# A change to a kernel

A Trainium2 kernel in raw Bass. Each change is traced through the code before it is run; then its result is given, and at the end why.

## The inputs

From the reference program:

~~~python
kernel_name = 'mk_early_fusion_d1_tok_img768_r4_4321bd'
~~~

The reference program's inputs, by name, type and shape:

~~~text
x: float32 [4, 3, 64, 64]
txt: float32 [4, 128, 192]
L0_tok_conv_w: float32 [192, 3, 4, 4]
L0_tok_conv_b: float32 [192]
L0_tok_k_w: float32 [96, 192]
L0_tok_k_b: float32 [96]
L0_tok_v_w: float32 [96, 192]
L0_tok_v_b: float32 [96]
L0_tok_q_w: float32 [96, 192]
L0_tok_q_b: float32 [96]
L0_tok_proj_w: float32 [192, 96]
L0_tok_proj_b: float32 [192]
L0_attn_Wqkv: float32 [192, 576]
L0_attn_bqkv: float32 [576]
L0_attn_Wb1: float32 [192, 128]
L0_attn_Wb2: float32 [128, 60]
L0_attn_temperature: float32 [1]
L0_attn_Wproj: float32 [192, 192]
L0_attn_bproj: float32 [192]
L0_attn_ln_w: float32 [192]
L0_attn_ln_b: float32 [192]
L0_attn_mn_w: float32 [16]
L0_attn_mn_b: float32 [16]
L0_ffn_router_w: float32 [8, 192]
L0_ffn_w1: float32 [8, 512, 192]
L0_ffn_w2: float32 [8, 192, 512]
~~~

## The kernel

This version passes the check below. Parts that the changes do not touch are left out, as marked.

~~~python
from contextlib import ExitStack
from math import log, prod
import concourse.bass as bass
from concourse import mybir
ALU = mybir.AluOpType
ACT = mybir.ActivationFunctionType
F32 = mybir.dt.float32
F16 = mybir.dt.float16
I32 = mybir.dt.int32
U32 = mybir.dt.uint32
AX_X = mybir.AxisListType.X
P = 128
B = 4
NI = 256
D = 192
DC = D // 2
KD = 96
NP1 = 3 * 4 * 4 + 1
CT = 3
T = B * CT
IT = NI // P
H = 12
DH = D // H
SLOT = 4 * DH
# ... lines 25 to 27 left out
VS = 64.0
FS = 16.0
VE = DH + 1
# ... lines 31 to 40 left out
WIN = STEP + LAG
# ... lines 42 to 51 left out
EPS = 1e-5
PI = 3.141592653589793
RSQRT_MAGIC = float(0x5F3759DF)
NO_TOKEN = 100000.0
def build(nc, A, x2_dram, y_dram, out):
    with ExitStack() as ctx:
# ... lines 58 to 78 left out
        (o,) = parts_of("first_place", (P, 2, CT * H * DH))
        o = o.rearrange("p b (h e) -> p b h e", e=DH)
        (bias_half,) = parts_of("first_place", (1, 3 * D))
        bias_half = bias_half.bitcast(F16).rearrange("p (v n) -> p v n", v=2)
        bq, pr = parts_of("second_place", (1, 3 * D), (P, T, 4 * H))
# ... lines 84 to 87 left out
        osq, x2T, keep, ls, ex, pb, tmp, selsum, tot, inc = parts_of(
            "third_place", (P, CT * H, DH), (DC, CT, 2 * P), (P, E, T), (P, T, E), (P, T, E), (P, T, E), (P, T, E), (P, T, E), (P, E, T), (P, E, T))
# ... lines 90 to 95 left out
        before = sb("before", [P, P])
# ... lines 97 to 113 left out
        prob = early[:, 0:2 * IT * NI].rearrange("p (b n m) -> p b n m", b=2, n=IT)
        probT = early[:, 2 * IT * NI:4 * IT * NI].rearrange("p (b n m) -> p b n m", b=2, n=IT)
        vs = early[:, 4 * IT * NI:4 * IT * NI + B * IT * D].rearrange("p (t d) -> p t d", d=D)
        nmax = sb("nmax", [P, B * IT])
        nbias = sb("nbias", [P, B * IT])
        rsum = sb("rsum", [P, B * IT])
        rinv = sb("rinv", [P, B * IT])
# ... lines 121 to 130 left out
        htemp = sb("htemp", [P, 1])
        stat = sb("stat", [P, T, 6])
        mv = sb("mv", [P, T, 2])
        nwt = sb("nwt", [P, 6, CT * H])
        r1 = sb("r1", [P, T])
        r12 = sb("r12", [P, T])
        nmr = sb("nmr", [P, T])
        sh = sb("sh", [P, T])
        xT = sb("xT", [P, 2, 3, P], F16)
        qk = sb("qk", [P, T, 2 * H, 4, DH], F16)
        ga = sb("ga", [P, T, 2 * H])
        gb = sb("gb", [P, T, 2 * H])
        gc = sb("gc", [P, T, H])
        gd = sb("gd", [P, T, H])
        gate1 = sb("gate1", [P, T, H])
        v32 = sb("v32", [P, T * H, DH])
# ... lines 147 to 150 left out
        osum = sb("osum", [P, CT * H])
# ... lines 152 to 165 left out
        cnti = sb("cnti", [P, E], I32)
        slot = sb("slot", [P, 2, T])
        sloti = sb("sloti", [P, 3, 2 * T], I32)
# ... lines 169 to 184 left out
        packi = sb("packi", [1, len(WINDOWS), 2], I32)
        expert = sb("expert", [1, len(WINDOWS)], I32)
        imp = sb("imp", [P, E])
        gate = sb("gate", [P, 2, T])
# ... lines 189 to 210 left out
        s_step = sem("step")
# ... lines 212 to 223 left out
        s_himg_ready = sem("himg_ready")
# ... lines 225 to 244 left out
        s_pr_ready = sem("pr_ready")
        s_ga_ready = sem("ga_ready")
        s_dph_ready = sem("dph_ready")
        s_sin_ready = sem("sin_ready")
        s_cos_ready = sem("cos_ready")
        s_int_ready = sem("int_ready")
        s_gate_tanh = sem("gate_tanh")
# ... lines 252 to 267 left out
        s_o_ready = sem("o_ready")
        s_osq_ready = sem("osq_ready")
        s_ohat_ready = sem("ohat_ready")
# ... lines 271 to 313 left out
        PT, XT = T - CT, T - 2 * CT
# ... lines 315 to 320 left out
        loads = [sum(2 if k == "w1b" else 1 for k, _ in jobs[n % 2:n + 1:2]) for n in range(len(jobs))]
# ... lines 322 to 327 left out
        def twice(t, n):
            return eb[:, t % 2, n * D:(n + 1) * D].rearrange("p (h e) -> p h e", e=DH).unsqueeze(2).broadcast_to([P, H, 2, DH])
# ... lines 330 to 334 left out
        yt = [v[:, 0:T * D].rearrange("p (t d) -> p t d", t=T) for v in (v32[:].rearrange("p t e -> p (t e)"), late)]
        block = ctx.enter_context(nc.Block())
        @block.sync
        def _(sp):
# ... lines 339 to 341 left out
            for b in range(B):
                sp.dma_start(h[:, CT * b + IT, :], A["txt"][b]).then_inc(s_txt_loaded, 16)
# ... lines 344 to 365 left out
            for b in range(B):
                for k in range(2):
                    r0 = k * NTOK + b * CT * P
                    sp.dma_start(yt[k][:, b * CT:(b + 1) * CT, :], y_dram[r0:r0 + CT * P, :].rearrange("(c p) d -> p c d", p=P)).then_inc(s_y_loaded[b], 16)
# ... lines 370 to 374 left out
        def _(pool):
            step = [0]
            def link(ins):
                step[0] += 1
                ins.then_inc(s_pool_step, 1)
                pool.wait_ge(s_pool_step, step[0])
# ... lines 381 to 386 left out
            step[0] = 6
# ... lines 388 to 402 left out
            for n in range(len(jobs)):
                w, high, low = staged(n, parts[jobs[n][0]][1])
                pool.wait_ge(s_w_high, n + 1)
                pool.tensor_tensor(low, w, high, ALU.subtract).then_inc(s_w_low, 1)
# ... lines 407 to 429 left out
        def _(pe):
# ... lines 431 to 448 left out
            def scores(b):
                pe.wait_ge(s_g_ready, b // 2 + 1)
                if b >= 2:
                    pe.wait_ge(s_prob_ready, IT * (b - 1))
# ... lines 453 to 455 left out
                for n in range(IT):
# ... lines 457 to 459 left out
            def values(i):
# ... lines 461 to 463 left out
                for n in range(IT):
                    m0 = (i * IT + n) * P
                    mm = pe.matmul(bank[5 + i % 2][:, n * D:(n + 1) * D], xp1[:, m0:m0 + P], wv, start=True, stop=True)
                mm.then_inc(s_vp_mm, 1)
            def prob_t(b):
                pe.wait_ge(s_prob_ready, IT * (b + 1))
# ... lines 470 to 474 left out
                for n in range(IT):
                    for j in range(IT):
                        mm = pe.transpose(bank[2 + b % 2][:, j * NI + n * P:j * NI + (n + 1) * P], prob[:, b % 2, n, j * P:(j + 1) * P], ident[:])
                mm.then_inc(s_pT_mm, 1)
            def himg(b):
# ... lines 480 to 482 left out
                if b >= 2:
                    pe.wait_ge(s_himg_ready, IT * (b - 1))
                for n in range(IT):
                    for j in range(IT):
                        mm = pe.matmul(bank[5 + b % 2][:, n * D:(n + 1) * D], probT[:, b % 2, j, n * P:(n + 1) * P], vs[:, b * IT + j, :],
                                       start=(j == 0), stop=(j == IT - 1))
# ... lines 489 to 512 left out
            def x_t(t):
# ... lines 514 to 516 left out
                else:
                    pe.wait_ge(s_prob_ready, B * IT)
# ... lines 519 to 531 left out
            def qkv(t):
                pe.wait_ge(s_xT_ready, t + 1)
                if t == 0:
# ... lines 535 to 537 left out
                    pe.wait_ge(s_himg_ready, B * IT)
# ... lines 539 to 550 left out
            def params(t):
                pe.wait_ge(s_gT_ready, t + 1)
                if t >= 1:
                    pe.wait_ge(s_pr_ready, t)
# ... lines 555 to 571 left out
            def heads_t(t):
                u = use["tr", t]
                take(u)
                pe.wait_ge(s_feat_ready, 2 * (t + 1))
                for half, full in ((0, s_t0_full), (1, s_t1_full)):
                    for g in range(G):
                        h0 = half * H + g * HG
                        mm = pe.transpose(bank[half][:, 0:G * P // 2].bitcast(F16)[:, g * P:(g + 1) * P], qk[:, t, h0:h0 + HG].rearrange("p h s e -> p (h s e)"), ident16[:])
                    mm.then_inc(full, 1)
# ... lines 581 to 597 left out
            def state_step(t):
                b, c = divmod(t, CT)
                pe.wait_ge(s_vg_ready, b + 1)
                if t == 0:
                    pe.wait_ge(s_pr_ready, T)
# ... lines 603 to 611 left out
            def numerators(t):
# ... lines 613 to 615 left out
                else:
                    pe.wait_ge(s_o_ready, t)
# ... lines 618 to 631 left out
            def outputs_t(t):
# ... lines 633 to 635 left out
                pe.wait_ge(s_ohat_ready, b + 1)
# ... lines 637 to 660 left out
            heads_t(0)
            qk_products(0)
            heads_t(1)
            state_step(0)
            for t in range(T + 1):
# ... lines 666 to 677 left out
                if t + 2 < T:
                    heads_t(t + 2)
            def last_route(b):
                pe.wait_ge(s_x2_ready, (b + 1) * CT)
                n = 2 * (b - B + 2)
                if n == 0:
                    pe.wait_ge(s_o_ready, T)
# ... lines 685 to 697 left out
            pe.wait_ge(s_ohat_ready, B)
# ... lines 699 to 801 left out
        def _(act):
# ... lines 803 to 807 left out
            for i in range(B):
                act.wait_ge(s_vp_mm, i + 1)
                act.activation(vs[:, i * IT:(i + 1) * IT, :].rearrange("p a d -> p (a d)"), bank[5 + i % 2][:, 0:IT * D], ACT.Copy).then_inc(s_vp_ready, 1)
            def softmax(b):
# ... lines 812 to 814 left out
                for n in range(IT):
                    i = b * IT + n
                    act.activation(prob[:, b % 2, n, :], bank[b % 2][:, n * NI:(n + 1) * NI], ACT.Exp, bias=nbias[:, i:i + 1],
                                   scale=KD ** -0.5, accum_out=rsum[:, i:i + 1]).then_inc(s_prob_ready, 1)
            def himg(b):
                act.wait_ge(s_himg_mm, b + 1)
                act.wait_ge(s_rinv_ready, b + 1)
                for n in range(IT):
                    i = b * IT + n
                    act.activation(h[:, b * CT + n, :], bank[5 + b % 2][:, n * D:(n + 1) * D], ACT.Copy, scale=rinv[:, i:i + 1]).then_inc(s_himg_ready, 1)
# ... lines 825 to 838 left out
                act.activation(xs[:, t % 2, 2 * P:P + D], xn[:, t % 2, P:D], ACT.Copy).then_inc(s_xhigh_ready, 1)
            x_high(0)
            x_high(1)
            for t in range(T + 2):
                if t < T:
                    act.wait_ge(s_qk_mm, t + 1)
                    if t >= 2:
                        act.wait_ge(s_feat_ready, 2 * (t - 1))
                    act.activation(eb[:, t % 2, :], bank[2 + t % 2][:, 0:2 * D], ACT.Exp, bias=ln_fs[:, 0:1], scale=1.0 / FS).then_inc(s_exp_ready, 1)
                    if t + 2 < T:
                        x_high(t + 2)
                    act.wait_ge(s_vb_mm, t + 1)
                    if t >= 2:
                        act.wait_ge(s_g1_ready, t - 1)
                    act.activation(th[:, t % 2, :], bank[4 + t % 2][:, D:D + R], ACT.Tanh, scale=sh[:, t:t + 1]).then_inc(s_tanh_ready, 1)
                    act.activation(v32[:, t * H:(t + 1) * H, :], bank[4 + t % 2][:, 0:D].rearrange("p (h e) -> p h e", e=DH), ACT.Copy,
                                   scale=1.0 / VS).then_inc(s_v_ready, 1)
                    act.wait_ge(s_f32_ready, t + 1)
                    for n in range(2):
                        act.activation(half_of(t, n, 0), twice(t, n), ACT.Copy).then_inc(s_fhigh_ready, 1)
                if 1 <= t <= T:
                    act.wait_ge(s_gT_mm, t)
                    if t >= 3:
                        act.wait_ge(s_pr_mm, t - 2)
                    act.activation(g1T[:, (t - 1) % 2, :], bank[6][:, 0:P], ACT.Copy).then_inc(s_gT_ready, 1)
# ... lines 864 to 878 stand in the diff
                    act.wait_ge(s_at_mm, t - 1)
                    act.wait_ge(s_num_mm, t - 1)
                act.wait_ge(s_t0_full, u + 1)
# ... lines 882 to 887 stand in the diff
            def rows_high(b):
                for c in range(CT):
                    act.wait_ge(s_x2_ready, b * CT + c + 1)
                    if b >= 2:
                        act.wait_ge(s_x2_stored[b % 2], 16 * CT)
# ... lines 893 to 899 stand in the diff
                if t < T:
                    for n in range(4):
                        act.wait_ge(s_mask_done, 4 * t + n + 1)
                        if t and n == 0:
                            act.wait_ge(s_num_mm, t)
                        i, g0 = n // 2, n % 2 * GB
                        act.activation(at_half[:, 0, i, g0:g0 + GB, :], atm[:, i, g0:g0 + GB, :], ACT.Copy).then_inc(s_athigh_ready, 1)
                    if t % CT < 2:
                        n = t // CT * 2 + t % CT
                        act.wait_ge(s_state32, n + 1)
                        act.activation(st_half[:, t % 2, 0, :], state[:], ACT.Copy).then_inc(s_sthigh_ready, 1)
                if 1 <= t and t + 1 < T:
                    heads_t(t + 1)
                if 0 <= t - 4 < PT:
                    u = use["o", t - 4]
                    act.wait_ge(s_t0_full, u + 1)
                    act.activation(oT[0:DC, u % 2, :, :].rearrange("p c n -> p (c n)"), bank[0][0:DC, 0:2 * P], ACT.Copy).then_inc(s_t0_free, 1)
                if t % CT == 1 and t // CT + 1 < B:
                    values_high(t // CT + 1)
                if t % CT == 1 and 0 <= (t - 7) // CT < B:
                    b = (t - 7) // CT
                    rows_high(b)
                if 0 <= t - 7 < XT:
                    u = use["x", t - 7]
                    act.wait_ge(s_t0_full, u + 1)
# ... lines 925 to 927 left out
                if t < len(jobs):
                    w, high, _low = staged(t)
                    act.wait_ge(s_w_loaded[t % 2], 16 * loads[t])
                    act.activation(w, w, ACT.Copy, scale=WS).then_inc(s_w_scaled, 1)
# ... lines 932 to 950 left out
            def silu(i, k, first=False):
                act.wait_ge(s_up_mm, i + 1)
                if not first:
                    act.wait_ge(s_low_ready, i - 1)
                    act.wait_ge(s_actT_mm, i - 1)
                act.activation(act32[:, k, :], bank[2 + k][:, :], ACT.Silu, scale=1.0 / WS).then_inc(s_act_ready, 1)
                act.activation(acth[:, k, :], bank[2 + k][:, :], ACT.Silu, scale=1.0 / WS).then_inc(s_high_ready, 1)
            def high_t(i, k, first=False):
                act.wait_ge(s_actT_mm, i + 1)
                if not first:
                    act.wait_ge(s_down_mm, i - 1)
                act.activation(actT[:, k, 0, :], bank[6][:, 0:FI // 2].bitcast(F16), ACT.Copy).then_inc(s_actT_high, 1)
            silu(0, 0, first=True)
            for i in range(1, LEAD):
                silu(i, i % 2, first=(i < 2))
                high_t(i - 1, (i - 1) % 2, first=(i < 3))
            with act.Fori(0, (NS - LEAD) // 4) as j:
                for k in range(LEAD, LEAD + 4):
                    silu(4 * j + k, k % 2)
                    high_t(4 * j + k - 1, (k - 1) % 2)
            high_t(NS - 1, (NS - 1) % 2)
        @block.vector
        def _(dve):
            step = [0]
            def link(ins):
# ... lines 976 to 990 stand in the diff
            link(dve.memset(vg[:, :, 0, DH:VE], 1.0))
            link(dve.memset(vg[:, :, 1, DH:VE], 0.0))
            dve.wait_ge(s_axt_mm, 1)
            dve.tensor_copy(axt[:].rearrange("p a n -> p (a n)"), bank[0][0:KD, 0:3 * NP1]).then_inc(s_axt_ready, 1)
            dve.wait_ge(s_setup_mm, 1)
            dve.tensor_copy(mt[:], bank[1][0:NP1, 0:NP1]).then_inc(s_mt_ready, 1)
            def negmax(b):
                dve.wait_ge(s_score_mm, b + 1)
                i = b * IT
                link(dve.tensor_reduce(nmax[:, i:i + IT], bank[b % 2][:, :].rearrange("p (n m) -> p n m", n=IT), AX_X, ALU.max, negate=True))
                dve.tensor_scalar(nbias[:, i:i + IT], nmax[:, i:i + IT], KD ** -0.5, None, ALU.mult).then_inc(s_nbias_ready, 1)
            negmax(0)
            negmax(1)
            dve.wait_ge(s_attn_loaded, 16 * 11)
            dve.wait_ge(s_lnb_mm, 1)
            dve.wait_ge(s_mnb_mm, 1)
            link(dve.tensor_tensor(bq[:, 0:512], bank[4][0:1, 0:512], bq[:, 0:512], ALU.add))
            link(dve.tensor_tensor(bq[:, 512:3 * D], bank[7][0:1, 0:3 * D - 512], bq[:, 512:3 * D], ALU.add))
            for w, scale in ((slice(0, 2 * D), FS), (slice(2 * D, 3 * D), VS)):
                link(dve.tensor_scalar(bq[:, w], bq[:, w], scale, None, ALU.mult))
            dve.tensor_tensor(wp[DC:DC + 1, 1, :], bank[3][DC:DC + 1, 0:D], bp[DC:DC + 1, :], ALU.add).then_inc(s_wp_ready, 1)
            for c in range(2):
                for w, scale in ((slice(0, 2 * D), FS), (slice(2 * D, 3 * D), VS)):
                    dve.tensor_scalar(wq[:, c, w], wq[:, c, w], lnw[:, c:c + 1], scale, ALU.mult, ALU.mult).then_inc(s_wq_ready, 1)
                dve.tensor_scalar(wp[0:DC, c, :], wp[0:DC, c, :], mnw[:, 0:1], None, ALU.mult).then_inc(s_wp_ready, 1)
            link(dve.tensor_scalar(htemp[:], temp[:], 0.1, 2.0, ALU.max, ALU.min))
            link(dve.tensor_scalar(htemp[:], htemp[:], 0.5, None, ALU.mult))
            def moments(t, src):
                link(dve.bn_stats(stat[:, t, :], src))
                link(dve.bn_aggr(mv[:, t, :], stat[:, t, :]))
            dve.wait_ge(s_txt_loaded, 16 * B)
            for b in range(B):
                moments(b * CT + IT, h[:, b * CT + IT, :])
            dve.wait_ge(s_wqhigh_ready, 2)
# ... lines 1025 to 1030 stand in the diff
                dve.wait_ge(s_pT_mm, b + 1)
                if b >= 2:
                    dve.wait_ge(s_himg_mm, b - 1)
                dve.tensor_copy(probT[:, b % 2, :, :].rearrange("p a n -> p (a n)"), bank[2 + b % 2][:, :]).then_inc(s_pT_ready, 1)
                if b + 2 < B:
                    negmax(b + 2)
                if b >= 1:
# ... lines 1038 to 1057 stand in the diff
                dve.tensor_scalar(xn[:, t % 2, :], h[:, t, :], r12[:, t:t + 1], nmr[:, t:t + 1], ALU.mult, ALU.add).then_inc(s_xn_ready, 1)
            def x_low(t):
                dve.wait_ge(s_xhigh_ready, 2 * (t + 1))
                dve.tensor_tensor(xs[:, t % 2, P:2 * P], xn[:, t % 2, 0:P], xs[:, t % 2, 0:P], ALU.subtract).then_inc(s_xlow_ready, 1)
                dve.tensor_tensor(xs[:, t % 2, P + D:2 * D], xn[:, t % 2, P:D], xs[:, t % 2, 2 * P:P + D], ALU.subtract).then_inc(s_xlow_ready, 1)
            def x_t(t):
                dve.wait_ge(s_xT_mm, t + 1)
                if t >= 2:
                    dve.wait_ge(s_vb_mm, t - 1)
                dve.tensor_copy(xT[:, t % 2, :, :].rearrange("p c n -> p (c n)"), bank[t % 2][:, 0:3 * P // 2].bitcast(F16)).then_inc(s_xT_ready, 1)
            normalize(0)
            normalize(1)
# ... lines 1070 to 1075 stand in the diff
                    dve.tensor_tensor(half_of(t, n, 1), twice(t, n), half_of(t, n, 0), ALU.subtract).then_inc(s_feat_ready, 1)
            for t in range(T):
                if t + 1 < T:
                    x_t(t + 1)
                if t + 2 < T:
                    normalize(t + 2)
                dve.wait_ge(s_exp_ready, t + 1)
                link(dve.tensor_scalar(eb[:, t % 2, :], eb[:, t % 2, :], FS, None, ALU.min))
                dve.scalar_tensor_tensor(out=eb[:, t % 2, :], in0=bank[2 + t % 2][:, 0:2 * D], scalar=0.0,
                                         in1=eb[:, t % 2, :], op0=ALU.max, op1=ALU.add).then_inc(s_f32_ready, 1)
                if t + 2 < T:
                    x_low(t + 2)
                dve.wait_ge(s_tanh_ready, t + 1)
                dve.wait_ge(s_v_ready, t + 1)
                if t >= 2:
                    dve.wait_ge(s_gT_mm, t - 1)
                dve.scalar_tensor_tensor(out=g1[:, t % 2, :], in0=th[:, t % 2, :], scalar=1.0, in1=bank[4 + t % 2][:, D:D + R],
                                         op0=ALU.add, op1=ALU.mult).then_inc(s_g1_ready, 1)
                if t:
                    features_low(t - 1)
            features_low(T - 1)
            dve.wait_ge(s_ga_ready, 2)
            dve.tensor_tensor(gc[:], gb[:, :, 0:H], gb[:, :, H:2 * H], ALU.subtract).then_inc(s_dph_ready, 1)
            link(dve.tensor_scalar(ga[:], ga[:], 1.0, None, ALU.add))
            link(dve.tensor_tensor(ga[:, :, 0:H], ga[:, :, 0:H], ga[:, :, H:2 * H], ALU.mult))
            dve.wait_ge(s_sin_ready, 1)
            link(dve.tensor_tensor(gc[:], gd[:], gd[:], ALU.mult))
            link(dve.tensor_scalar(gc[:], gc[:], -2.0, 1.0, ALU.mult, ALU.add))
            link(dve.tensor_tensor(gc[:], gc[:], gc[:], ALU.mult))
            link(dve.tensor_scalar(gc[:], gc[:], 2.0, -1.0, ALU.mult, ALU.add))
            dve.tensor_tensor(gc[:], gc[:], ga[:, :, 0:H], ALU.mult).then_inc(s_cos_ready, 1)
            dve.wait_ge(s_gate_tanh, 2)
            link(dve.tensor_scalar(gate1[:], gate1[:], 0.5, 1.5, ALU.mult, ALU.add))
            def gated_values(b):
                w = slice(b * CT * H, (b + 1) * CT * H)
                g_ = gate1[:].rearrange("p t h -> p (t h)")[:, w]
                dve.tensor_tensor(v32[:, w, :], v32[:, w, :], g_.unsqueeze(2).broadcast_to([P, CT * H, DH]), ALU.mult).then_inc(s_gated, 1)
            def values_low(b):
                w = slice(b * CT * H, (b + 1) * CT * H)
                dve.wait_ge(s_vhigh_ready, b + 1)
                dve.tensor_tensor(vg[:, w, 1, 0:DH], v32[:, w, :], vg[:, w, 0, 0:DH], ALU.subtract).then_inc(s_vg_ready, 1)
# ... lines 1117 to 1124 stand in the diff
                    dve.wait_ge(s_xlo_ready, 2 * (t0 - CT))
                for cc in range(CT):
                    dve.tensor_scalar(x2[:, b % 2, cc, :], h[:, t0 + cc, :], r[:, cc:cc + 1], nm[:, cc:cc + 1],
                                      ALU.mult, ALU.add).then_inc(s_x2_ready, 1)
            def rows_low(b):
                for cc in range(CT):
                    dve.wait_ge(s_xhi_ready, 2 * (b * CT + cc + 1))
# ... lines 1132 to 1141 stand in the diff
                        dve.wait_ge(s_atlow_ready, 4 * t)
                    for n in range(4):
# ... lines 1144 to 1149 stand in the diff
                        if n:
# ... lines 1151 to 1163 stand in the diff
                    if c == 2 and b + 1 < B:
                        values_low(b + 1)
                    for n in range(4):
                        i, g0 = n // 2, n % 2 * GB
# ... lines 1168 to 1190 stand in the diff
                    dve.wait_ge(s_num_mm, t + 1)
                    num = bank[6][:, 0:H * VE].rearrange("p (h e) -> p h e", e=VE)
                    link(dve.tensor_scalar(rden[:, 0, :], num[:, :, DH], 1e-6, None, ALU.add))
                    link(dve.reciprocal(rden[:, 1, :], rden[:, 0, :]))
                    dve.tensor_tensor(o[:, b % 2, c * H:(c + 1) * H, :], num[:, :, 0:DH], rden[:, 1, :].unsqueeze(2).broadcast_to([P, H, DH]),
                                      ALU.mult).then_inc(s_o_ready, 1)
            def bt(v, n=E):
                return v.unsqueeze(2).broadcast_to([P, T, n])
            def be(v):
                return v.unsqueeze(1).broadcast_to([P, T, E])
            dve.wait_ge(s_iota_ready, 5)
            link(dve.memset(keep, 1.0))
            link(dve.memset(keep[:, :, 0:1], 0.0))
            for k in range(WIN // 2):
                ins = dve.memset(pow8[:].rearrange("p (a k) -> p a k", a=2)[:, :, k], float(8 ** k))
            link(ins)
            t0 = PT - 1
            dve.wait_ge(s_t1_full, use["o", t0] + 1)
# ... lines 1209 to 1215 stand in the diff
                dve.wait_ge(s_last_proj, i + 1)
                link(dve.tensor_tensor(hs, bank[4 + i][:, 0:n * D], hs, ALU.add))
            for t in range(PT, T):
                ins = dve.bn_stats(stat[:, t, :], h[:, t, :])
            link(ins)
# ... lines 1221 to 1227 stand in the diff
            mx, e1, e2, b1, b2, rs, z = (small[:, n, :] for n in range(7))
            link(dve.tensor_reduce(mx, lg[:], AX_X, ALU.max))
            dve.tensor_tensor(ls, lg[:], bt(mx), ALU.subtract).then_inc(s_ls_ready, 1)
            dve.wait_ge(s_ls_ready, 1)
            def first_of(eq, dst):
                link(dve.tensor_tensor(eq, eq, be(iota_e[:]), ALU.mult))
                link(dve.tensor_reduce(mx, eq, AX_X, ALU.min))
                link(dve.tensor_tensor(dst, be(iota_e[:]), bt(mx), ALU.is_equal))
            link(dve.tensor_scalar(tmp, ls, 0.0, None, ALU.is_equal))
            first_of(tmp, sel[:, 0, :, :])
            link(dve.scalar_tensor_tensor(out=pb, in0=sel[:, 0, :, :], scalar=-1e30, in1=ls, op0=ALU.mult, op1=ALU.add))
            link(dve.tensor_reduce(mx, pb, AX_X, ALU.max))
            link(dve.tensor_tensor(tmp, pb, bt(mx), ALU.is_equal))
            first_of(tmp, sel[:, 1, :, :])
            dve.tensor_tensor(selsum, sel[:, 0, :, :], sel[:, 1, :, :], ALU.add).then_inc(s_sel_ready, 1)
            dve.wait_ge(s_ex_ready, 1)
            link(dve.tensor_reduce(z, ex, AX_X, ALU.add))
            link(dve.reciprocal(rs, z))
            dve.tensor_tensor(pb, ex, bt(rs), ALU.mult).then_inc(s_pb_ready, 1)
            dve.wait_ge(s_rank_mm, 1)
            link(dve.tensor_copy(tot, bank[0][:, T * E:2 * T * E].rearrange("p (t e) -> p e t", e=E)))
            flat = lambda v: v.rearrange("p e t -> p (e t)")
            link(dve.tensor_tensor_scan(flat(inc), flat(keep), flat(tot), 0.0, ALU.mult, ALU.add))
            link(dve.tensor_scalar(cnti[:], inc[:, :, T - 1], float(P - 1), None, ALU.add))
            link(dve.tensor_scalar(cnti[:], cnti[:], 7, None, ALU.logical_shift_right))
            link(dve.tensor_copy(cnt[:, 0, :], cnti[:]))
            link(dve.tensor_tensor_scan(cnt[:, 1, :], ones[:, 0:E], cnt[:, 0, :], 0.0, ALU.mult, ALU.add))
            link(dve.tensor_tensor(cnt[:, 2, :], cnt[:, 1, :], cnt[:, 0, :], ALU.subtract))
            link(dve.tensor_tensor(inc, inc, tot, ALU.subtract))
# ... lines 1257 to 1259 left out
            for k in range(2):
                link(dve.tensor_tensor(ls, sel[:, k, :, :], tmp, ALU.mult))
                link(dve.tensor_reduce(slot[:, k, :], ls, AX_X, ALU.add))
            link(dve.tensor_copy(sloti[:, 0, :], slot[:].rearrange("p k t -> p (k t)")))
            link(dve.tensor_scalar(sloti[:, 1, :], sloti[:, 0, :], 7, None, ALU.logical_shift_right))
            link(dve.tensor_scalar(sloti[:, 2, :], sloti[:, 0, :], P - 1, None, ALU.bitwise_and))
            link(dve.tensor_copy(slotf[:], sloti[:, 1:3, :]))
            for n in range(2 * T):
                ins = dve.tensor_scalar(cola[:, n, :], iota_p16[:], slotf[:, 1, n:n + 1], None, ALU.is_equal)
            ins.then_inc(s_onehot_ready, 1)
            link(dve.tensor_tensor(cole, iota_p[:, 0:NSP].unsqueeze(1).broadcast_to([P, 2 * T, NSP]),
                                   slotf[:, 0, :].unsqueeze(2).broadcast_to([P, 2 * T, NSP]), ALU.is_equal))
            link(dve.tensor_scalar(colb[:, :, 0, :], cole, row1[:, 0:1], None, ALU.mult))
            dve.tensor_tensor(colb[:, :, 1, :], cole, choice1[:].unsqueeze(2).broadcast_to([P, 2 * T, NSP]), ALU.mult).then_inc(s_onehot_ready, 1)
            link(dve.tensor_tensor(passed, cnt[0:1, 1, :].unsqueeze(1).broadcast_to([1, NSP, E]),
                                   iota_p[0:1, 0:NSP].unsqueeze(2).broadcast_to([1, NSP, E]), ALU.is_le))
            link(dve.tensor_reduce(expf[:], passed, AX_X, ALU.add))
            link(dve.tensor_scalar(expf[:], expf[:], float(E - 1), None, ALU.min))
            for n, i in enumerate(WINDOWS):
                ins = dve.tensor_tensor(packf[:, n, :], expf[:, i:i + WIN], pow8[:], ALU.mult)
            link(ins)
            link(dve.tensor_reduce(packs[:], packf[:].rearrange("p n (a k) -> p n a k", a=2), AX_X, ALU.add))
# ... lines 1282 to 1298 left out
            def low(i, k, first=False):
# ... lines 1300 to 1302 left out
                dve.tensor_tensor(actl[:, k, :], act32[:, k, :], acth[:, k, :], ALU.subtract).then_inc(s_low_ready, 1)
# ... lines 1304 to 1314 left out
            link(dve.tensor_reduce(imp[:], bank[5][:, 0:T * E].rearrange("p (t e) -> p e t", e=E), AX_X, ALU.add))
            link(dve.tensor_scalar(imp[:], imp[:], 0.1, 0.91, ALU.mult, ALU.add))
            for k, ek, bk in ((0, e1, b1), (1, e2, b2)):
                link(dve.tensor_tensor(ls, sel[:, k, :, :], ex, ALU.mult))
                link(dve.tensor_reduce(ek, ls, AX_X, ALU.add))
                link(dve.tensor_tensor(ls, sel[:, k, :, :], be(imp[:]), ALU.mult))
                link(dve.tensor_reduce(bk, ls, AX_X, ALU.add))
            link(dve.tensor_tensor(e1, e1, b2, ALU.mult))
            link(dve.tensor_tensor(e2, e2, b1, ALU.mult))
            link(dve.tensor_tensor(z, e1, e2, ALU.add))
            link(dve.reciprocal(rs, z))
            link(dve.tensor_tensor(gate[:, 0, :], e1, rs, ALU.mult))
            link(dve.tensor_tensor(gate[:, 1, :], e2, rs, ALU.mult))
            rows_t(0, 0, first=True)
            rows_t(1, 1, first=True)
            low(0, 0, first=True)
            rows_t(2, 0)
            low_t(0, 0, first=True)
            low(1, 1, first=True)
            for i in range(2, LEAD):
                rows_t(i + 1, (i + 1) % 2)
                low_t(i - 1, (i - 1) % 2, first=(i < 3))
                low(i, i % 2)
                result(i - 2, (i - 2) % 4, rnd=(i - 2) // 4 or None)
            with dve.Fori(0, (NS - LEAD) // 4) as j:
                for k in range(LEAD, LEAD + 4):
                    i = 4 * j + k
                    rows_t(i + 1, (k + 1) % 2)
                    low_t(i - 1, (k - 1) % 2)
                    low(i, k % 2)
                    result(i - 2, (k - 2) % 4, rnd=j + (k - 2) // 4)
            low_t(NS - 1, (NS - 1) % 2)
            for i in range(NS - 2, NS):
# ... lines 1348 to 1355 stand in the diff
    import numpy as np
    import concourse.bacc as _bacc
    from concourse.bass_utils import run_bass_kernel_spmd as _run
    a = {k: np.asarray(v) for k, v in inputs.items()}
    f32 = np.float32
    two = lambda w: np.ascontiguousarray(w.reshape(2, DC, -1).transpose(1, 0, 2))
    rest_twice = lambda w: np.stack([w[0:P], np.concatenate([w[P:D], w[P:D]], 0)], 1)
    unit = np.zeros((1, NP1), f32)
    unit[0, NP1 - 1] = 1.0
    x = a["x"].reshape(B, 3, 16, 4, 16, 4).transpose(1, 3, 5, 0, 2, 4).reshape(48, B * NI)
    wb2 = a["L0_attn_Wb2"].reshape(R, H, 5)
    lay = {
        "xp1": np.concatenate([x, np.ones((1, B * NI), f32)], 0),
        "cwb": two(np.concatenate([a["L0_tok_conv_w"].reshape(D, 48), a["L0_tok_conv_b"][:, None]], 1)),
        "wtok": two(np.concatenate([a["L0_tok_q_w"], a["L0_tok_k_w"], a["L0_tok_v_w"]], 0).T),
        "btok": np.concatenate([a["L0_tok_q_b"], a["L0_tok_k_b"], a["L0_tok_v_b"]])[None],
        "unit": unit,
        "pjt": a["L0_tok_proj_w"].T,
        "pjb": a["L0_tok_proj_b"][None],
        "txt": a["txt"],
        "wq": rest_twice(np.concatenate([a["L0_attn_Wqkv"], a["L0_attn_Wb1"]], 1)),
        "lnw": rest_twice(a["L0_attn_ln_w"][:, None])[:, :, 0],
        "lnb": rest_twice(a["L0_attn_ln_b"][:, None])[:, :, 0],
        "bqkv": a["L0_attn_bqkv"][None],
        "wb2": np.concatenate([wb2[:, :, i] for i in (0, 2, 1, 3)], 1),
        "wp": two(a["L0_attn_Wproj"]),
        "mnw": np.tile(a["L0_attn_mn_w"], DC // DH)[:, None],
        "mnb": np.tile(a["L0_attn_mn_b"], DC // DH)[:, None],
        "bproj": a["L0_attn_bproj"][None],
        "temp": np.broadcast_to(a["L0_attn_temperature"][None], (P, 1)),
# ... lines 1386 to 1399 left out
~~~

## The check

Each version is built for the chip and then run in the instruction-level simulator with its race detector on. The run must end, and the outputs must be finite and agree with the reference within bounds. A version can fail by a data race, a semaphore race, a deadlock, NaN or inf, wrong values, a read of memory that it has not written, or a refusal by the build. The simulator fills memory that was never written with NaN and refuses most reads of bytes that still belong to an earlier tile.

## Change 1, to the kernel above

~~~diff
--- before.py
+++ after.py
@@ -864,15 +864,6 @@
                 if t >= 2:
                     act.wait_ge(s_pr_mm, t - 1)
                     act.activation(pr[:, t - 2, :], bank[7][:, 0:4 * H], ACT.Copy, scale=sh[:, t - 2:t - 1]).then_inc(s_pr_ready, 1)
-            act.wait_ge(s_pr_ready, T)
-            act.activation(ga[:], pr[:, :, 0:2 * H], ACT.Tanh, scale=0.5).then_inc(s_ga_ready, 1)
-            act.activation(gb[:], pr[:, :, 2 * H:4 * H], ACT.Tanh).then_inc(s_ga_ready, 1)
-            act.wait_ge(s_dph_ready, 1)
-            act.activation(gd[:], gc[:], ACT.Sin, scale=PI / 4).then_inc(s_sin_ready, 1)
-            act.wait_ge(s_cos_ready, 1)
-            act.activation(gd[:], gc[:], ACT.Tanh, scale=0.25).then_inc(s_gate_tanh, 1)
-            act.wait_ge(s_gate_tanh, 1)
-            act.activation(gate1[:], gd[:], ACT.Tanh, scale=htemp[:, 0:1]).then_inc(s_gate_tanh, 1)
             def heads_t(t):
                 u = use["tr", t]
                 if t >= 2:
@@ -882,6 +873,16 @@
                 act.activation(qT[:, t % 2, :], bank[0][:, 0:G * P // 2].bitcast(F16), ACT.Copy).then_inc(s_t0_free, 1)
                 act.wait_ge(s_t1_full, u + 1)
                 act.activation(kT[:, t % 2, :], bank[1][:, 0:G * P // 2].bitcast(F16), ACT.Copy).then_inc(s_t1_free, 1)
+            act.wait_ge(s_pr_ready, T)
+            act.activation(ga[:], pr[:, :, 0:2 * H], ACT.Tanh, scale=0.5).then_inc(s_ga_ready, 1)
+            act.activation(gb[:], pr[:, :, 2 * H:4 * H], ACT.Tanh).then_inc(s_ga_ready, 1)
+            heads_t(0)
+            act.wait_ge(s_dph_ready, 1)
+            act.activation(gd[:], gc[:], ACT.Sin, scale=PI / 4).then_inc(s_sin_ready, 1)
+            act.wait_ge(s_cos_ready, 1)
+            act.activation(gd[:], gc[:], ACT.Tanh, scale=0.25).then_inc(s_gate_tanh, 1)
+            act.wait_ge(s_gate_tanh, 1)
+            act.activation(gate1[:], gd[:], ACT.Tanh, scale=htemp[:, 0:1]).then_inc(s_gate_tanh, 1)
             def values_high(b):
                 act.wait_ge(s_gated, b + 1)
                 act.activation(vg[:, b * CT * H:(b + 1) * CT * H, 0, 0:DH], v32[:, b * CT * H:(b + 1) * CT * H, :], ACT.Copy).then_inc(s_vhigh_ready, 1)
@@ -893,7 +894,6 @@
                     xrow = xr[:, b % 2 * CT + c, :]
                     act.activation(xrow[:, 0:P], x2[:, b % 2, c, 0:P], ACT.Copy).then_inc(s_xhi_ready, 1)
                     act.activation(xrow[:, 2 * P:P + D], x2[:, b % 2, c, P:D], ACT.Copy).then_inc(s_xhi_ready, 1)
-            heads_t(0)
             heads_t(1)
             values_high(0)
             for t in range(T + 1):
@@ -976,15 +976,29 @@
                 step[0] += 1
                 ins.then_inc(s_step, 1)
                 dve.wait_ge(s_step, step[0])
-            def rsqrt(y, a, w):
+            def after(ins):
+                step[0] += 1
+                ins.then_inc(s_step, 1)
+                return step[0]
+            def rsqrt_steps(y, a, w):
                 sq = nwt[:, 5, 0:w]
                 yi = y.bitcast(I32)
-                link(dve.tensor_scalar(yi, a.bitcast(I32), 1, None, ALU.logical_shift_right))
-                link(dve.tensor_scalar(yi, yi, -1.0, RSQRT_MAGIC, ALU.mult, ALU.add))
+                n = after(dve.tensor_scalar(yi, a.bitcast(I32), 1, None, ALU.logical_shift_right))
+                yield
+                dve.wait_ge(s_step, n)
+                n = after(dve.tensor_scalar(yi, yi, -1.0, RSQRT_MAGIC, ALU.mult, ALU.add))
                 for _ in range(3):
-                    link(dve.tensor_tensor(sq, y, y, ALU.mult))
-                    link(dve.scalar_tensor_tensor(out=sq, in0=sq, scalar=-0.5, in1=a, op0=ALU.mult, op1=ALU.mult))
-                    link(dve.scalar_tensor_tensor(out=y, in0=sq, scalar=1.5, in1=y, op0=ALU.add, op1=ALU.mult))
+                    yield
+                    dve.wait_ge(s_step, n)
+                    n = after(dve.tensor_tensor(sq, y, y, ALU.mult))
+                    yield
+                    dve.wait_ge(s_step, n)
+                    n = after(dve.scalar_tensor_tensor(out=sq, in0=sq, scalar=-0.5, in1=a, op0=ALU.mult, op1=ALU.mult))
+                    yield
+                    dve.wait_ge(s_step, n)
+                    n = after(dve.scalar_tensor_tensor(out=y, in0=sq, scalar=1.5, in1=y, op0=ALU.add, op1=ALU.mult))
+                yield
+                dve.wait_ge(s_step, n)
             dve.memset(ones[:], 1.0).then_inc(s_ones_ready, 1)
             dve.memset(ones16[:], 1.0).then_inc(s_ones_ready, 1)
             dve.memset(oT[DC:DC + 1, :, :, :], 1.0).then_inc(s_ones_ready, 1)
@@ -1025,6 +1039,17 @@
             dve.tensor_tensor(w_half[:, 1, 0, :], wq[:, 0, :], w_half[:, 0, 0, :], ALU.subtract).then_inc(s_wqlow_ready, 1)
             dve.tensor_tensor(w_half[0:D - P, 1, 1, :], wq[0:D - P, 1, :], w_half[0:D - P, 0, 1, :], ALU.subtract).then_inc(s_wqlow_ready, 1)
             dve.tensor_tensor(bias_half[:, 1, :], bq, bias_half[:, 0, :], ALU.subtract).then_inc(s_wqlow_ready, 1)
+            def two_norms(t0, t1):
+                n = t1 - t0
+                a, r = nwt[:, 0, 0:2 * n], nwt[:, 1, 0:2 * n]
+                link(dve.tensor_scalar(a[:, 0:n], mv[:, t0:t1, 1], EPS, None, ALU.add))
+                link(dve.scalar_tensor_tensor(out=a[:, n:2 * n], in0=a[:, 0:n], scalar=EPS, in1=mv[:, t0:t1, 1], op0=ALU.mult, op1=ALU.add))
+                for _ in rsqrt_steps(r, a, 2 * n):
+                    pass
+                dve.tensor_copy(r12[:, t0:t1], r[:, n:2 * n])
+                dve.scalar_tensor_tensor(out=nmr[:, t0:t1], in0=mv[:, t0:t1, 0], scalar=-1.0, in1=r[:, n:2 * n], op0=ALU.mult, op1=ALU.mult)
+                link(dve.tensor_tensor(a[:, 0:n], r[:, 0:n], a[:, n:2 * n], ALU.mult))
+                link(dve.scalar_tensor_tensor(out=sh[:, t0:t1], in0=a[:, 0:n], scalar=0.5, in1=r[:, n:2 * n], op0=ALU.mult, op1=ALU.mult))
             for b in range(B):
                 dve.wait_ge(s_prob_ready, IT * (b + 1))
                 dve.reciprocal(rinv[:, b * IT:(b + 1) * IT], rsum[:, b * IT:(b + 1) * IT]).then_inc(s_rinv_ready, 1)
@@ -1038,20 +1063,7 @@
                     for n in range(IT):
                         dve.wait_ge(s_himg_ready, (b - 1) * IT + n + 1)
                         moments((b - 1) * CT + n, h[:, (b - 1) * CT + n, :])
-            for n in range(IT):
-                dve.wait_ge(s_himg_ready, (B - 1) * IT + n + 1)
-                moments((B - 1) * CT + n, h[:, (B - 1) * CT + n, :])
-            mean, var = mv[:, :, 0], mv[:, :, 1]
-            va, r2 = nwt[:, 0, 0:T], nwt[:, 1, 0:T]
-            link(dve.tensor_scalar(va, var, EPS, None, ALU.add))
-            rsqrt(r1[:], va, T)
-            link(dve.tensor_tensor(va, var, r1[:], ALU.mult))
-            link(dve.tensor_tensor(va, va, r1[:], ALU.mult))
-            link(dve.tensor_scalar(va, va, EPS, None, ALU.add))
-            rsqrt(r2, va, T)
-            link(dve.scalar_tensor_tensor(out=sh[:], in0=va, scalar=0.5, in1=r2, op0=ALU.mult, op1=ALU.mult))
-            link(dve.tensor_tensor(r12[:], r1[:], r2, ALU.mult))
-            link(dve.scalar_tensor_tensor(out=nmr[:], in0=mean, scalar=-1.0, in1=r12[:], op0=ALU.mult, op1=ALU.mult))
+            two_norms(0, T - CT)
             def normalize(t):
                 if t >= 2:
                     dve.wait_ge(s_xlow_ready, 2 * (t - 1))
@@ -1070,6 +1082,10 @@
             x_low(0)
             x_low(1)
             x_t(0)
+            for n in range(IT):
+                dve.wait_ge(s_himg_ready, (B - 1) * IT + n + 1)
+                moments((B - 1) * CT + n, h[:, (B - 1) * CT + n, :])
+            two_norms(T - CT, T)
             def features_low(t):
                 for n in range(2):
                     dve.wait_ge(s_fhigh_ready, 2 * t + n + 1)
@@ -1117,8 +1133,10 @@
             def second_norm(b):
                 t0 = b * CT
                 va, r, nm = nwt[:, 2, 0:CT], nwt[:, 3, 0:CT], nwt[:, 4, 0:CT]
-                link(dve.tensor_scalar(va, mv[:, t0:t0 + CT, 1], EPS, None, ALU.add))
-                rsqrt(r, va, CT)
+                n = after(dve.tensor_scalar(va, mv[:, t0:t0 + CT, 1], EPS, None, ALU.add))
+                yield
+                dve.wait_ge(s_step, n)
+                yield from rsqrt_steps(r, va, CT)
                 link(dve.scalar_tensor_tensor(out=nm, in0=mv[:, t0:t0 + CT, 0], scalar=-1.0, in1=r, op0=ALU.mult, op1=ALU.mult))
                 if b >= 2:
                     dve.wait_ge(s_t0_full, use["x", t0 - 2 * CT + CT - 1] + 1)
@@ -1132,10 +1150,41 @@
                     xrow, xf = xr[:, b % 2 * CT + cc, :], x2[:, b % 2, cc, :]
                     dve.tensor_tensor(xrow[:, P:2 * P], xf[:, 0:P], xrow[:, 0:P], ALU.subtract).then_inc(s_xlo_ready, 1)
                     dve.tensor_tensor(xrow[:, P + D:2 * D], xf[:, P:D], xrow[:, 2 * P:P + D], ALU.subtract).then_inc(s_xlo_ready, 1)
-            gated_values(0)
-            values_low(0)
+            def head_norm(b):
+                ob = o[:, b % 2, :, :]
+                va, r = nwt[:, 0, :], nwt[:, 1, :]
+                dve.wait_ge(s_o_ready, (b + 1) * CT)
+                n = after(dve.tensor_reduce(osum[:], ob, AX_X, ALU.add))
+                yield
+                dve.wait_ge(s_step, n)
+                n = after(dve.tensor_scalar(osum[:], osum[:], 1.0 / DH, None, ALU.mult))
+                yield
+                dve.wait_ge(s_step, n)
+                n = after(dve.tensor_tensor(ob, ob, osum[:].unsqueeze(2).broadcast_to([P, CT * H, DH]), ALU.subtract))
+                yield
+                dve.wait_ge(s_step, n)
+                n = after(dve.tensor_tensor(osq, ob, ob, ALU.mult))
+                yield
+                dve.wait_ge(s_step, n)
+                n = after(dve.tensor_reduce(va, osq, AX_X, ALU.add))
+                yield
+                dve.wait_ge(s_step, n)
+                n = after(dve.tensor_scalar(va, va, 1.0 / DH, EPS, ALU.mult, ALU.add))
+                yield
+                dve.wait_ge(s_step, n)
+                yield from rsqrt_steps(r, va, CT * H)
+                dve.tensor_tensor(ob, ob, r.unsqueeze(2).broadcast_to([P, CT * H, DH]), ALU.mult).then_inc(s_ohat_ready, 1)
+            def go_on(chain):
+                next(chain, None)
+            def finish(chain):
+                for _ in chain:
+                    pass
             for t in range(T + 1):
+                chain = iter(())
                 b, c = divmod(t, CT)
+                if c == 0 and b:
+                    chain = head_norm(b - 1)
+                    go_on(chain)
                 if t < T:
                     dve.wait_ge(s_at_mm, t + 1)
                     if t:
@@ -1144,6 +1193,7 @@
                         i, g0 = n // 2, n % 2 * GB
                         dve.tensor_tensor(atm[:, i, g0:g0 + GB, :], bank[2 + n][:, 0:GB * P].rearrange("p (g l) -> p g l", g=GB),
                                           causal[:].unsqueeze(1).broadcast_to([P, GB, P]), ALU.mult).then_inc(s_mask_done, 1)
+                        go_on(chain)
                     if c < 2:
                         n = 2 * b + c
                         dve.wait_ge(s_state_mm, n + 1)
@@ -1151,13 +1201,26 @@
                             dve.wait_ge(s_state_ready, n)
                         dve.tensor_tensor(state[:], bank[7][:, 0:H * VE],
                                           headmask[:].rearrange("p g h e -> p (g h e)"), ALU.mult).then_inc(s_state32, 1)
+                        go_on(chain)
+                    if t == 0:
+                        gated_values(0)
+                        values_low(0)
                 if 0 <= t - 5 < T:
                     tt = t - 5
                     u = use["o", tt]
                     dve.wait_ge(s_t1_full, u + 1)
                     dve.tensor_tensor(h[:, tt, :], bank[1][:, 0:D], h[:, tt, :], ALU.add).then_inc(s_t1_free, 1)
+                    go_on(chain)
                     dve.wait_ge(s_t1_free, u + 1)
-                    moments(tt, h[:, tt, :])
+                    n = after(dve.bn_stats(stat[:, tt, :], h[:, tt, :]))
+                    go_on(chain)
+                    dve.wait_ge(s_step, n)
+                    n = after(dve.bn_aggr(mv[:, tt, :], stat[:, tt, :]))
+                    go_on(chain)
+                    dve.wait_ge(s_step, n)
+                    if tt % CT == CT - 1:
+                        chain = second_norm(tt // CT)
+                        go_on(chain)
                 if t < T:
                     if c == 1 and b + 1 < B:
                         gated_values(b + 1)
@@ -1168,23 +1231,11 @@
                         dve.wait_ge(s_athigh_ready, 4 * t + n + 1)
                         dve.tensor_tensor(at_half[:, 1, i, g0:g0 + GB, :], atm[:, i, g0:g0 + GB, :], at_half[:, 0, i, g0:g0 + GB, :],
                                           ALU.subtract).then_inc(s_atlow_ready, 1)
+                        go_on(chain)
                     if c < 2:
                         dve.wait_ge(s_sthigh_ready, 2 * b + c + 1)
                         dve.tensor_tensor(st_half[:, t % 2, 1, :], state[:], st_half[:, t % 2, 0, :], ALU.subtract).then_inc(s_state_ready, 1)
-                if 0 <= t - 5 and (t - 5) % CT == CT - 1:
-                    second_norm((t - 5) // CT)
-                if c == 0 and 1 <= b <= B:
-                    ob = o[:, (b - 1) % 2, :, :]
-                    va, r = nwt[:, 0, :], nwt[:, 1, :]
-                    dve.wait_ge(s_o_ready, t)
-                    link(dve.tensor_reduce(osum[:], ob, AX_X, ALU.add))
-                    link(dve.tensor_scalar(osum[:], osum[:], 1.0 / DH, None, ALU.mult))
-                    link(dve.tensor_tensor(ob, ob, osum[:].unsqueeze(2).broadcast_to([P, CT * H, DH]), ALU.subtract))
-                    link(dve.tensor_tensor(osq, ob, ob, ALU.mult))
-                    link(dve.tensor_reduce(va, osq, AX_X, ALU.add))
-                    link(dve.tensor_scalar(va, va, 1.0 / DH, EPS, ALU.mult, ALU.add))
-                    rsqrt(r, va, CT * H)
-                    dve.tensor_tensor(ob, ob, r.unsqueeze(2).broadcast_to([P, CT * H, DH]), ALU.mult).then_inc(s_ohat_ready, 1)
+                finish(chain)
                 if t % CT == 2 and 0 <= t - 8:
                     rows_low((t - 8) // CT)
                 if t < T:
@@ -1209,7 +1260,7 @@
             dve.tensor_tensor(h[:, t0, :], bank[1][:, 0:D], h[:, t0, :], ALU.add).then_inc(s_t1_free, 1)
             dve.wait_ge(s_t1_free, len(misc))
             moments(t0, h[:, t0, :])
-            second_norm(B - 2)
+            finish(second_norm(B - 2))
             for i, n in ((0, 2), (1, 1)):
                 ts = slice(PT + 2 * i, PT + 2 * i + n)
                 hs = h[:, ts, :].rearrange("p t d -> p (t d)")
@@ -1221,7 +1272,7 @@
             for t in range(PT, T):
                 ins = dve.bn_aggr(mv[:, t, :], stat[:, t, :])
             link(ins)
-            second_norm(B - 1)
+            finish(second_norm(B - 1))
             rows_low(B - 2)
             rows_low(B - 1)
             dve.wait_ge(s_last_logits, 2)
@@ -1348,8 +1399,12 @@
                 result(i, i % 4, rnd=i // 4)
             for b in range(B):
                 dve.wait_ge(s_y_loaded[b], 32)
-                for t in range(b * CT, (b + 1) * CT):
-                    link(dve.scalar_tensor_tensor(out=h[:, t, :], in0=yt[0][:, t, :], scalar=gate[:, 0, t:t + 1], in1=h[:, t, :], op0=ALU.mult, op1=ALU.add))
+                ts = range(b * CT, (b + 1) * CT)
+                for t in ts:
+                    n = after(dve.scalar_tensor_tensor(out=h[:, t, :], in0=yt[0][:, t, :], scalar=gate[:, 0, t:t + 1], in1=h[:, t, :],
+                                                       op0=ALU.mult, op1=ALU.add))
+                dve.wait_ge(s_step, n)
+                for t in ts:
                     dve.scalar_tensor_tensor(out=h[:, t, :], in0=yt[1][:, t, :], scalar=gate[:, 1, t:t + 1], in1=h[:, t, :],
                                              op0=ALU.mult, op1=ALU.add).then_inc(s_sum_ready, 1)
 def kernel(**inputs):
~~~

### Trace

1. Hunks in order.
- ACT: the gate block (`ga`, `gb`, `gd`, `gate1`) moves below the definition of `heads_t`, and `heads_t(0)` goes between the `gb` and `gd` activations. Banks 0, 1; `qT`, `kT`; `s_t0_full`, `s_t1_full`, `s_dph_ready`.
- ACT: the old `heads_t(0)` before `heads_t(1)` is removed.
- DVE: `rsqrt` becomes the generator `rsqrt_steps`, with `after` and explicit waits on `s_step`; `nwt` row 5.
- DVE: new `two_norms(t0, t1)` writes `nwt` rows 0 and 1, `r12`, `nmr`, `sh`.
- DVE: the last image moments and the full-width norm are removed; `two_norms(0, T - CT)` comes before `normalize`.
- DVE: the moments of tiles 9 and 10 and `two_norms(T - CT, T)` come after `x_t(0)`.
- DVE: `second_norm` becomes a generator; `head_norm` is new.
- DVE: `gated_values(0)` and `values_low(0)` move from before the t loop into trip 0, after the `c < 2` block. `v32`, `vg`, `s_gated`, `s_vg_ready`.
- DVE: loop trips advance `chain`; `finish(chain)` replaces the two serial blocks.
- DVE tail: `finish(second_norm(...))` twice.
- DVE end: the sums over `h` are split into two passes per b.

2. ACT's `heads_t(0)`, moved earlier. It waits for `s_t0_full` and `s_t1_full`. PE's `heads_t(0)` waits on `s_feat_ready` 2, which DVE gives in `features_low(0)`, before DVE waits on `s_ga_ready`. PE reaches `heads_t(0)` before `state_step(0)`, which holds the `s_pr_ready` wait. Does it depend on anything ACT has not yet issued? Nothing printed does: `s_pr_ready` T is already complete. What `take(u)` waits for is left out. `gd` still follows `s_dph_ready` 1 and `gate1` still follows `s_gate_tanh` 1.

3. `rsqrt_steps`. Every instruction increments `s_step` and is followed by a wait for its own number before its dependent. When another DVE instruction using `after` runs in between, the number only grows, and `n` belongs to the chain's own instruction. The last statement waits for the final `y`. Sound if the caller consumes the generator, and `two_norms` does.

4. `two_norms` arithmetic. Let v be the variance. a1 = v + EPS and a2 = a1*EPS + v. The old r12 was rsqrt(a1) * rsqrt(v/a1 + EPS) = rsqrt(a2), the same. The old `sh` was 0.5*sqrt(a2/a1); the new one is 0.5 * r(a1) * a2 * r(a2), the same. The width 2n is 18, then 6, within CT*H = 36. The first call needs moments 0 to 8: text tiles 2, 5, 8 come earlier, and image tiles of b = 0..2 come in the b loop at b = 1..3. `normalize(9)` is reached at loop t = 7, after the second call. ACT reads `sh[9]` only after `s_vb_mm` 10, behind an `xT` copy that DVE issues after the second call. `r12` and `nmr` have no increment of their own, but two linked instructions follow on the strict FIFO Vector queue before `normalize`, and DVE waits on `s_step` for each of them, which covers the two earlier writes as well. Values hold.

5. Now the moved values. Trip t = 0 on DVE, in order, with b = 0 and c = 0:
- `dve.wait_ge(s_at_mm, t + 1)`: value 1, from `qk_products(0)`.
- four masks into `atm`, `s_mask_done` 1 to 4.
- `if c < 2:` n = 0, `dve.wait_ge(s_state_mm, n + 1)`: value 1.
- the product of `bank[7]` and `headmask` into `state`, `s_state32` 1.
- `if t == 0: gated_values(0)` and `values_low(0)`: `s_gated` 1, then a wait on `s_vhigh_ready` 1, then `s_vg_ready` 1.
Can `s_state_mm` reach 1 before `s_vg_ready` does?

6. PE side. The printed order is `heads_t(0)`, `qk_products(0)`, `heads_t(1)`, `state_step(0)`. `state_step(0)` begins with `pe.wait_ge(s_vg_ready, b + 1)`, b = 0, so value 1. The matmuls behind that wait are left out, but the step builds the state from the keys and the values in `vg`, and DVE's `s_state_mm` wait counts exactly n = 2b + c steps. The only printed increment of `s_vg_ready` is in `values_low`, whose first call is now the one in trip 0. No earlier call remains: the lines `gated_values(0)` and `values_low(0)` before the loop are deleted.

7. The cycle. DVE stops at `s_state_mm >= 1`. PE stops in `state_step(0)` at `s_vg_ready >= 1`. ACT finishes `heads_t(0)` and `heads_t(1)`, then `values_high(0)` waits for `s_gated >= 1`, which `gated_values(0)` would give on DVE. All three queues are in order here, and DVE cannot pass its wait. Could another state matmul raise `s_state_mm` to 1 earlier? The lines inside `qk_products` and between the helpers are left out; but a product of bank 7 used as the state needs gated values, and `state_step` is where the values wait stands. In the version before the change, `values_low(0)` preceded the wait, so PE was released. DMA and Pool do not produce `s_vg_ready` in any printed line.

8. Remaining places. Chain ownership: `head_norm` starts at t % 3 == 0, and `second_norm` at tt % 3 == 2, that is t = 7, 10, which is t % 3 == 1. Neither overwrites the other, and `finish(chain)` drains each in its trip, so `nwt` row 5 is not shared at once. `head_norm(b - 1)` waits for `s_o_ready` b*CT = t, given in trip t - 1. At t = 12 it runs with no masks and `finish` completes it. `rows_low` at t = 9 comes after trip 7's chain. None has a printed conflict.

9. `second_norm` inside the chain waits on `s_x2_ready` consumers only through `s_t0_full` and `s_xlo_ready`, as before, and now one place earlier than the `at_half` subtractions. For t = 7 (b = 0) the `b >= 2` waits are absent. For b = 2 at t = 13 the loop has ended, so the tail's `finish(second_norm(B - 2))` serves. No further cycle is visible.

10. The final sums: six passes over distinct `h[:, t, :]`. The wait for the last `n` on one in-order queue covers the first three before the second three. The operands are unchanged.

11. Weighing. The one fault is the order in trip 0: a wait for the state matmul placed before the only producer of the values that the matmul waits for. It happens on every schedule and before any output, so it is met first. The forecast is a hang, with DVE, PE and ACT waiting on each other. What remains unseen is the exact place of the `s_state_mm` increment.

Verdict before the run: it deadlocks (chance of passing: 4 in 100).

### Result

The version deadlocked.

~~~text
DeadlockException: Deadlock detected!
simulate(): machine quiescent with 33 timeline(s) still parked — deadlock:
  core 0 I-174: parked on SemWait { wait: SyncWait { sync_type: semaphore, id: 190, ant_name: Some("w_high"), wait_mode: sem_ge_imm, wait_value: Some(1), wait_reg: None }, receive_overhead_ns: 35 }
  core 0 I-4222: parked on SemWait { wait: SyncWait { sync_type: semaphore, id: 156, ant_name: Some("gated"), wait_mode: sem_ge_imm, wait_value: Some(1), wait_reg: None }, receive_overhead_ns: 8 }
[cut]
~~~

## Trying a fix

Steps 5 to 7 found it: the printed `gated` wait for 1 is ACT's in `values_high(0)`; `w_high` for 1 is Pool's, downstream of ACT's stalled loop. The message is cut. `gated_values(0)` and `values_low(0)` must precede the `s_state_mm` wait, still behind trip 0's masks.

~~~diff
--- before.py
+++ after.py
@@ -1195,4 +1195,7 @@
                                           causal[:].unsqueeze(1).broadcast_to([P, GB, P]), ALU.mult).then_inc(s_mask_done, 1)
                         go_on(chain)
+                    if t == 0:
+                        gated_values(0)
+                        values_low(0)
                     if c < 2:
                         n = 2 * b + c
@@ -1203,7 +1206,4 @@
                                           headmask[:].rearrange("p g h e -> p (g h e)"), ALU.mult).then_inc(s_state32, 1)
                         go_on(chain)
-                    if t == 0:
-                        gated_values(0)
-                        values_low(0)
                 if 0 <= t - 5 < T:
                     tt = t - 5
~~~

After the masks, `s_gated` 1 releases ACT, `s_vhigh_ready` 1 releases `values_low(0)`, and `s_vg_ready` 1 releases PE's `state_step(0)` before DVE waits for `s_state_mm`. No count changes. The remaining risk is a fault the hang hid: the earlier ACT `heads_t(0)` may meet left-out aliases or bank waits, and the interleaved chains have not yet run. A pass is more likely than not. Chance of passing: 80 in 100.

The patched version passed the check.

The run confirms that the cycle is gone and that no second fault shows in the simulator; the patched version was not run on a chip. The patch cures the fault: only the two calls move ahead of the state block, they stay behind trip 0's masks, and the rest of the change is kept. "must precede" holds for the state wait only: a place before the masks would do as well, as in the kernel above. The `w_high` reading rests partly on left-out lines.

## Why change 1 failed

The deciding rule comes from the code: a queue that stops at a wait issues nothing behind it, and here the missing increment stood behind that wait. Before the change both calls stood ahead of the loop, so nothing in trip 0 could hold them back.

A chip would hang too. The Trainium skill's page "Debugging Trainium Hangs" names unsatisfiable semaphore waits as a cause of hangs. Not run on a chip.

The trace in hindsight. The verdict was right, for the right cause; steps 5 to 7 decided it.
Step 6: "counts exactly n = 2b + c steps"; the wait is for n + 1, so 1 in trip 0.
Step 8: "`rows_low` at t = 9"; `t % CT == 2` with t at least 8 gives t = 8 and 11.
Step 9: "now one place earlier than the `at_half` subtractions"; `second_norm` has 12 yields and gets five advances before `finish(chain)`, so its `x2` writes stay after those subtractions; the loop runs it only for b = 0 and 1, so the `b >= 2` waits are reached only in the tail.
Step 10: "six passes over distinct `h[:, t, :]`"; there are two passes over three tiles per b.
Steps 2, 6 and 7 leaned on left-out lines (`take`, the state matmuls and their increment). The result supports the cycle, and the pass of the patched version settles the other doubts for the simulator only.

To carry over. When a producer call moves later on an in-order queue, list each wait it now stands behind, and follow the increment of each through the other engines to see whether it needs that very producer.
